# A change to a kernel

A Trainium2 kernel in raw Bass. Each change is traced through the code before it is run; then its result is given, and at the end why.

## The inputs

From the reference program:

~~~python
kernel_name = 'mk_gnn_ffn_d1_gnn_r8_42f988'
_drawn_inputs = setup_inputs
def setup_inputs(seed: int=0):
    np.random.seed(seed)
    _w = jnp.asarray
    def _rec_inputs():
        import jax
        import jax.numpy as jnp
        _gk = jax.random.key(seed)
        x = -0.0006008 + 1.001 * jax.random.normal(jax.random.fold_in(_gk, 1), (6250, 256), jnp.float32)
        src = jax.random.randint(jax.random.fold_in(_gk, 2), (100000,), 0, 6250, jnp.int32)
        dst = jax.random.randint(jax.random.fold_in(_gk, 3), (100000,), 0, 6250, jnp.int32)
        _o = jnp.argsort(dst, stable=True)
        src = src[_o]
        dst = dst[_o]
        return (x, src, dst)
    x, src, dst = _rec_inputs()
    def _L0_gnn_setup():
        import jax, jax.numpy as jnp
        import numpy as np
        N_NODES = 1250
        key = jax.random.key(seed)
        k1, k2, k3, k4 = jax.random.split(key, 4)
        h = jax.random.normal(k1, (N_NODES, 256), dtype=jnp.float32)
        edge_index = jax.random.randint(k2, (2, 40000), 0, N_NODES, dtype=jnp.int64)
        W = jax.random.normal(k3, (256, 512), dtype=jnp.float32) * (1.0 / np.sqrt(512.0))
        b = jax.random.normal(k4, (256,), dtype=jnp.float32) * 0.01
        return {'h': h, 'edge_index': edge_index, 'W': W, 'b': b}
    _L0_gnn_all = _L0_gnn_setup()
    _L0_gnn_in = {k: v for k, v in _L0_gnn_all.items() if k in ('W', 'b')}
    del _L0_gnn_all
    def _L0_ffn_setup():
        import jax, jax.numpy as jnp
        import numpy as np
        E = 8
        K = 2
        D = 256
        H = 512
        DOUT = 256
        EPS = 1e-05
        key = jax.random.key(seed)
        ks = jax.random.split(key, 9)
        s = 0.02
        return {'x': jax.random.normal(ks[0], (4, 1024, D), jnp.float32), 'gamma': 1.0 + 0.05 * jax.random.normal(ks[1], (D,), jnp.float32), 'beta': 0.05 * jax.random.normal(ks[2], (D,), jnp.float32), 'Wr': 0.01 * jax.random.normal(ks[3], (D, E), jnp.float32), 'br': jnp.zeros((E,), jnp.float32), 'W1': s * jax.random.normal(ks[4], (E, D, H), jnp.float32), 'b1': s * jax.random.normal(ks[5], (E, H), jnp.float32), 'W2': s * jax.random.normal(ks[6], (E, H, DOUT), jnp.float32), 'b2': s * jax.random.normal(ks[7], (E, DOUT), jnp.float32)}
    _L0_ffn_all = _L0_ffn_setup()
    _L0_ffn_in = {k: v for k, v in _L0_ffn_all.items() if k in ('gamma', 'beta', 'Wr', 'br', 'W1', 'b1', 'W2', 'b2')}
    del _L0_ffn_all
    return {'x': x, 'src': src, 'dst': dst, 'L0_gnn_W': _L0_gnn_in['W'], 'L0_gnn_b': _L0_gnn_in['b'], 'L0_ffn_gamma': _L0_ffn_in['gamma'], 'L0_ffn_beta': _L0_ffn_in['beta'], 'L0_ffn_Wr': _L0_ffn_in['Wr'], 'L0_ffn_br': _L0_ffn_in['br'], 'L0_ffn_W1': _L0_ffn_in['W1'], 'L0_ffn_b1': _L0_ffn_in['b1'], 'L0_ffn_W2': _L0_ffn_in['W2'], 'L0_ffn_b2': _L0_ffn_in['b2']}
def setup_inputs(seed=0):
    import zlib
    import numpy as np
    out = dict(_drawn_inputs(seed))
    spreads = {'L0_ffn_br': (0.0, 0.1)}
    factors = {'L0_gnn_b': 7.441,
     'L0_ffn_gamma': 7.443,
     'L0_ffn_beta': 6.444,
     'L0_ffn_b1': 8.0,
     'L0_ffn_b2': 5.237}
    for name, (base, spread) in spreads.items():
        noise = np.random.default_rng([zlib.crc32(name.encode()), seed]).standard_normal(out[name].shape)
        drawn = base * np.exp(spread * noise) if base else spread * noise
        out[name] = jnp.asarray(drawn.astype(out[name].dtype))
    for name, factor in factors.items():
        out[name] = (out[name] * factor).astype(out[name].dtype)
    return out
~~~

## The kernel

This version passes the check below. Parts that the changes do not touch are left out, as marked.

~~~python
import concourse.bass as bass
from concourse import mybir
F32 = mybir.dt.float32
BF16 = mybir.dt.bfloat16
I32 = mybir.dt.int32
U32 = mybir.dt.uint32
ALU = mybir.AluOpType
ACT = mybir.ActivationFunctionType
AX_X = mybir.AxisListType.X
ds = bass.ds
P = 128
EPS = 1e-5
class Signal:
    def __init__(self, nc, name):
        self.sem = nc.alloc_semaphore(name)
    def up(self, instruction):
        instruction.then_inc(self.sem, 1)
    def wait(self, engine, item=0):
        if item >= 0:
            engine.wait_ge(self.sem, item + 1)
class Own:
    def __init__(self, nc, name, engine):
        self.sem, self.engine, self.count = nc.alloc_semaphore(name), engine, 0
    def up(self, instruction):
        instruction.then_inc(self.sem, 1)
        self.count += 1
    def settle(self):
        self.engine.wait_ge(self.sem, self.count)
    def then(self, instruction):
        self.up(instruction)
        self.settle()
def build(nc, x, src, dst, gnn_w, gnn_b, gamma, beta, wr, br, w1, b1, w2, b2, out):
    pe, dve, act, pool, sp = nc.tensor, nc.vector, nc.scalar, nc.gpsimd, nc.sync
    N, D = x.shape
    (E,) = src.shape
    X, _, H = w1.shape
    DO = w2.shape[2]
    DC, HC = D // P, H // P
    NT = -(-N // P)
    ET = -(-E // P)
    TAIL = N - (NT - 1) * P
    LB = 7
    NLB = NT // LB
    assert NT == LB * NLB and D == 256 and DO == D and H == 512 and X == 8
    SPR = 17
    STEPS = ET + NT - 1
# ... lines 47 to 58 stand in the diff
    FULL_FS = FIRSTS - (FG - 1) * FS
    assert FS <= P and 0 < FULL_FS <= FS and NT + 1 <= P
    TABLE = ET + 1
    FULL_ROWS, REST = E // P, E % P
    assert FULL_ROWS == ET - 1 and REST
    NOWHERE = 2 * NT * P
    WHOLE = 512 // SPR * SPR
    GW = D + 1
    BANKS = 3
# ... lines 68 to 71 left out
    SIZES = [6, 6, 6, 5, 5, 5, 4, 3, 3, 2, 2, 1, 1]
    BATCHES = [(sum(SIZES[:b]), sum(SIZES[:b + 1])) for b in range(len(SIZES))]
    BM = max(hi - lo for lo, hi in BATCHES)
    NB = len(BATCHES)
# ... lines 76 to 83 left out
    UPTO = [0] + [max(0, -(-(2 * P * hi - SHORT) // P)) for _, hi in BATCHES[:-1]] + [ALL_TILES]
    JB = max(UPTO[b + 1] - UPTO[b] for b in range(NB))
    LISTED = [sum(-(-(UPTO[a + 1] - UPTO[a]) // 4) * 4 for a in range(b)) for b in range(NB + 1)]
# ... lines 87 to 89 left out
    def sb(name, shape, dt=F32):
        return nc.alloc_sbuf_tensor(name, shape, dt)
    def sem(name):
        return nc.alloc_semaphore(name)
    h_rows = nc.dram_tensor("h_rows", (NT * P, D), F32).ap()
    x_rows = nc.dram_tensor("x_rows", (NT * P, D), F32).ap()
    comb = nc.dram_tensor("comb", (TABLE, 2 * P), I32).ap()
    queue = nc.dram_tensor("queue", (QROWS, ROW), F32).ap()
    def at(base, offset, *shape):
        n = 1
        for s in shape:
            n *= s
        v = base[:, offset:offset + n]
        if len(shape) == 2:
            v = v.rearrange("p (a b) -> p a b", a=shape[0])
# ... lines 105 to 118 stand in the diff
    pair_t = sb("pair_t", [P, 2 * D])
    xn_t = sb("xn_t", [P, D])
# ... lines 121 to 134 stand in the diff
    served = sb("served", [P, X + 1])
    small = sb("small", [P, 6, BM])
    u1, sd2, rr, nm, dif, half = (small[:, n, :] for n in range(6))
# ... lines 138 to 143 left out
    place = sb("place", [P, 2, BM])
    place_i = sb("place_i", [P, 2, 2, BM], I32)
# ... lines 146 to 150 left out
    off_i, ew_i = sb("off_i", [P, QT], I32), sb("ew_i", [P, QT], I32)
    wcol = sb("wcol", [P, YB])
    tok_idx = sb("tok_idx", [P, YB, 2], I32)
    out_halves = out.rearrange("n (h d) -> (n h) d", h=2)
    pslot_i = sb("pslot_i", [1, X], I32)
    zcol = sb("zcol", [P, 1])
    padrow = sb("padrow", [P, ROW])
    pcol_i, step_i, qbase_i, e_idx = sb("pcol_i", [P, 1], I32), sb("step_i", [P, GB], I32), sb("qbase_i", [P, X], I32), sb("e_idx", [P, GB], I32)
    bound = sb("bound", [P, 2])
    xall, o = at(region, 0, NT, D)
    hst = [None, None]
# ... lines 162 to 167 stand in the diff
    fst_i, o = at(wflat, 0, FG)
# ... lines 169 to 178 stand in the diff
    tab_i, o = at(eflat, 0, GB, 2 * P)
    tab_f, o = at(eflat, o, GB, 2 * P)
    tab_i = tab_i.bitcast(I32)
    pflat = pay[:, :, :, :].rearrange("p a b c -> p (a b c)")
    wg_sb, o = at(pflat, 0, 2, 2 * D)
    pad_d, o = at(pflat, o, P)
    pad_s, o = at(pflat, o, P)
    rstd, o = at(pflat, o, NT)
    nmr, o = at(pflat, o, NT)
    sd, o = at(pflat, o, NLB, LB)
    mvh, o = at(pflat, o, NLB * LB, 2)
    diag, o = at(pflat, o, NT)
    less, o = at(pflat, o, NT)
    order, o = at(pflat, o, NT)
    counts, o = at(pflat, o, 2)
# ... lines 194 to 199 stand in the diff
    step_col, o = at(pflat, o, GB)
    w128, o = at(pflat, o, GB)
    e_col, o = at(pflat, o, GB)
    pad_d, pad_s = pad_d.bitcast(I32), pad_s.bitcast(I32)
    assert o <= 2 * BM * ROW
    grow, o = at(wflat, 0, RING, GW)
    hot, o = at(wflat, o, SPR, P)
# ... lines 207 to 217 left out
    psum = [nc.alloc_psum_tensor(f"psum{n}", [P, 512], F32) for n in range(8)]
    STEP_BANKS, PAIR, ROUTE, TURN, HID, COUNT = psum[0:3], psum[3], psum[4], psum[5], psum[6], psum[7]
    s_fst, s_dst, s_src, s_pads, s_gw, s_small, s_tail = (sem(n) for n in ("s_fst", "s_dst", "s_src", "s_pads", "s_gw", "s_small", "s_tail"))
    s_x = [sem(f"s_x{b}") for b in range(NLB)]
    s_hst = [sem("s_hst0"), sem("s_hst1")]
    s_tab, s_xrows, s_w1, s_w2 = sem("s_tab"), sem("s_xrows"), sem("s_w1"), sem("s_w2")
    got = [sem(f"got{k}") for k in range(RING)]
    s_own = sem("s_own")
    s_out = [sem(f"s_out{b}") for b in range(NB)]
    s_sent = [sem(f"s_sent{b}") for b in range(NB)]
# ... lines 228 to 235 stand in the diff
    dst_f, src_f, dst_t, src_t, rel_up, srcs_up, ring_ones, acc_zero = (
        Signal(nc, n) for n in ("dst_f", "src_f", "dst_t", "src_t", "rel_up", "srcs_up", "ring_ones", "acc_zero"))
    summed, added, hot_up = Signal(nc, "summed"), Signal(nc, "added"), Signal(nc, "hot_up")
    deg_up, agg_up, pair_up, pair_cp, prod_up, x1_up = (Signal(nc, n) for n in ("deg_up", "agg_up", "pair_up", "pair_cp", "prod_up", "x1_up"))
    var_up, sd_up, rr_up, xn_up = (Signal(nc, n) for n in ("var_up", "sd_up", "rr_up", "xn_up"))
    lt_up, lt_cp, lg_up, dif_up, ex_up, both_up, rank_up, rank_cp, place_up, total_up, list_up = (
        Signal(nc, n) for n in ("lt_up", "lt_cp", "lg_up", "dif_up", "ex_up", "both_up", "rank_up", "rank_cp", "place_up", "total_up", "list_up"))
    beta_up, br_mm, b1_mm, b1_up, b1_t, b1_cp, w1_up, wr_up, padrow_up, zeros_up = (
        Signal(nc, n) for n in ("beta_up", "br_mm", "b1_mm", "b1_up", "b1_t", "b1_cp", "w1_up", "wr_up", "padrow_up", "zeros_up"))
# ... lines 245 to 263 stand in the diff
    LISTS = [t + 7 for t in CHOICE]
    SCATTER = [t + AHEAD if t + AHEAD < STEPS else max(t + 3, STEPS) for t in PLACES]
    begin_at = []
    for b in range(NB):
        t = SCATTER[b] + 2 * size(b) + 7 if SCATTER[b] < STEPS else max(PLACES[b] + 8, STEPS + 5)
        for j in range(UPTO[b], UPTO[b + 1]):
            if begin_at:
                t = max(t, begin_at[-1] + (PACE if begin_at[-1] + PACE < STEPS else 3))
# ... lines 272 to 315 left out
    def sync_head():
        for b in range(NLB):
            if b == 1:
                pads_up.wait(sp)
# ... lines 320 to 323 left out
            t0, t1 = b * LB, min((b + 1) * LB, NT - 1)
            sp.dma_start(xall[:, t0:t1, :], x[t0 * P:t1 * P, :].rearrange("(t p) d -> p t d", p=P)).then_inc(s_x[b], 16)
        tail_up.wait(sp)
        sp.dma_start(xall[0:TAIL, NT - 1, :], x[(NT - 1) * P:N, :]).then_inc(s_tail, 16)
        for b in range(NLB):
# ... lines 329 to 352 stand in the diff
                row = sp.value_load(base_row[0:1, r:r + 1], min_val=0, max_val=(NT - 1) * P)
                sp.dma_start(own[:, 0, :], h_rows[ds(row, P), :]).then_inc(s_own, 16)
                sp.dma_start(own[:, 1, :], x_rows[ds(row, P), :]).then_inc(s_own, 16)
            for r in ends(t - 9):
                x1_up.wait(sp, r)
                row = sp.value_load(base_row[0:1, r:r + 1], min_val=0, max_val=(NT - 1) * P)
                b = next(b for b in range(NB) if r < BATCHES[b][1])
                sp.dma_start(out[ds(row, P), :], acc[:, r, 0:D]).then_inc(s_out[b], 16)
# ... lines 361 to 363 left out
            if t == LISTS[NB - 2] + 2:
# ... lines 365 to 367 left out
                for g in starts:
                    row = sp.snap(g, donate=True, min_val=0, max_val=IDLE - 2 * P)
                    sp.dma_start(queue[ds(row, 2 * P), :].rearrange("(a p) d -> p a d", p=P),
                                 padrow[:, :].unsqueeze(1).broadcast_to([P, 2, ROW])).then_inc(s_pad, 16)
            for j in begins(t + FETCH):
                h, b = j % 2, batch_of(j)
                if j in UPTO:
                    list_up.wait(sp, b)
                    sp.wait_ge(s_sent[b], 16 * 2 * (BATCHES[b][1] - BATCHES[b][0]))
# ... lines 377 to 381 left out
                sp.dma_start(qrow[h], queue[ds(row, P), :]).then_inc(s_row[h], 16)
        landed(sp, ALL_TILES - 1)
        for b, (lo, hi) in enumerate(BATCHES):
            sp.wait_ge(s_out[b], 16 * (hi - lo))
    def scalar_head():
        firsts = dst[P:E:P]
        act.dma_start(fst_i[0:FS, 0:FG - 1], firsts[0:(FG - 1) * FS].rearrange("(g p) -> p g", p=FS), allow_slow_non_contiguous=True).then_inc(s_fst, 16)
        pads_up.wait(act, 1)
        act.dma_start(fst_i[0:FULL_FS, FG - 1:FG], firsts[(FG - 1) * FS:FIRSTS].unsqueeze(1), allow_slow_non_contiguous=True).then_inc(s_fst, 16)
        full = FULL_ROWS * P
        act.dma_start(comb[0:FULL_ROWS, 0:P], dst[0:full].rearrange("(a b) -> a b", b=P)).then_inc(s_dst, 16)
        act.dma_start(comb[0:FULL_ROWS, P:2 * P], src[0:full].rearrange("(a b) -> a b", b=P)).then_inc(s_src, 16)
# ... lines 394 to 404 stand in the diff
            ln_up.wait(act, b)
            if b >= 2:
                act.wait_ge(s_hst[b % 2], 16 * (b // 2))
            for j in range(LB):
# ... lines 409 to 420 stand in the diff
            for r in ends(t - 1):
                deg_up.wait(act, r)
                agg_up.up(act.activation(acc[:, r, 0:D], acc[:, r, 0:D], ACT.Identity, scale=rdeg[:, r:r + 1]))
            for r in ends(t - 4):
# ... lines 425 to 436 stand in the diff
                cols = slice(lo - BATCHES[b][0], hi - BATCHES[b][0])
                var_up.wait(act, g)
                sd_up.up(act.activation(sd2[:, cols], u1[:, cols], ACT.Sqrt))
            for g in closes(t - 12):
                b, lo, hi = GROUPS[g]
# ... lines 442 to 444 left out
                for r in range(lo, hi):
                    n = r - BATCHES[b][0]
                    xn_up.up(act.activation(pay[:, b % 2, n, 0:D], acc[:, r, 0:D], ACT.Identity, bias=nm[:, n:n + 1], scale=rr[:, n:n + 1]))
            for r in logits_at(t):
# ... lines 449 to 455 stand in the diff
                    continue
                dif_up.wait(act, b)
                n = BATCHES[b][1] - BATCHES[b][0]
                ex_up.up(act.activation(half[:, 0:n], dif[:, 0:n], ACT.Tanh, scale=0.5))
            for j in begins(t):
# ... lines 461 to 469 left out
                xt_up.up(act.copy(xt[j % 2], turned(j)[:, 0:D]))
            for j in begins(t - 3):
# ... lines 472 to 474 left out
                for k in range(HC):
                    i = act.activation(gel[j % 2][:, k * P:(k + 1) * P], hidden(j)[:, k * P:(k + 1) * P], ACT.Gelu, bias=b1_col[:, ds(e + k * X, 1)])
                gel_up.up(i)
            for j in results(t - 2):
# ... lines 479 to 488 stand in the diff
        pool.wait_ge(s_pads, 16 * 6)
        for g in range(GB):
            pool.indirect_dma_start(tab_i[0:GS, g, :], None, comb, bass.IndirectOffsetOnAxis(e_idx[0:GS, g:g + 1], 0)).then_inc(s_tab, 16)
    def gpsimd_stream():
        pool.wait_ge(s_hst[0], 16 * ((NLB + 1) // 2))
        pool.wait_ge(s_hst[1], 16 * (NLB // 2))
# ... lines 495 to 504 stand in the diff
                        if n == 0:
                            place_up.wait(pool, b)
                            if b == NB - 1:
                                pool.wait_ge(s_pad, 16 * (X + 1))
                        pool.indirect_dma_start(queue, bass.IndirectOffsetOnAxis(place_i[:, b % 2, n % 2, n // 2:n // 2 + 1], 0),
                                                pay[:, b % 2, n // 2, :], None).then_inc(s_sent[b], 16)
# ... lines 511 to 517 stand in the diff
                if j < WHOLE_ROWS:
                    landed(pool, j - 1)
                    pool.indirect_dma_start(out, bass.IndirectOffsetOnAxis(tok_idx[:, j % YB, 0:1], 0), ysb[j % YB], None,
                                            compute_op=ALU.add).then_inc(s_add, 16)
                else:
                    if j == WHOLE_ROWS:
                        landed(pool, j - 1)
                    for side in range(2):
                        if j > WHOLE_ROWS:
                            pool.wait_ge(s_half[side], 16 * (j - WHOLE_ROWS))
                        pool.indirect_dma_start(out_halves, bass.IndirectOffsetOnAxis(tok_idx[:, j % YB, side:side + 1], 0),
                                                ysb[j % YB][:, side * P:(side + 1) * P], None, compute_op=ALU.add).then_inc(s_half[side], 16)
    def tensor_head():
        consts_up.wait(pe)
        fst_up.wait(pe)
        for side in range(2):
# ... lines 534 to 539 stand in the diff
        ranked.up(pe.matmul(psum[3][0:NT, 0:2], less[0:NT, 0:NT], counts[0:NT, 0:2], start=True, stop=True))
        pe.wait_ge(s_gw, 16)
        for c in range(2 * DC):
            for o_ in range(2):
                i = pe.transpose(psum[4 + c // 2][:, (c % 2) * D + o_ * P:(c % 2) * D + (o_ + 1) * P],
                                 wg_sb[:, o_, c * P:(c + 1) * P], ident[:, :])
# ... lines 546 to 555 stand in the diff
        for g in range(GB):
            dst_f.wait(pe, g)
            i = pe.transpose(psum[4 + g // 4][:, (g % 4) * GS:(g % 4 + 1) * GS], tab_f[0:GS, g, 0:P], ident[0:GS, 0:GS])
            if g in (3, GB - 1):
                dst_t.up(i)
        for g in range(GB):
            src_f.wait(pe, g)
            i = pe.transpose(psum[6 + g // 4][:, (g % 4) * GS:(g % 4 + 1) * GS], tab_f[0:GS, g, P:2 * P], ident[0:GS, 0:GS])
            if g in (3, GB - 1):
# ... lines 565 to 581 stand in the diff
                x1_up.wait(pe, r - 1)
                for c in range(DC):
                    pe.transpose(PAIR[:, c * P:(c + 1) * P], own[:, 0, c * P:(c + 1) * P], ident[:, :])
                for c in range(DC):
                    i = pe.transpose(PAIR[:, D + c * P:D + (c + 1) * P], acc[:, r, c * P:(c + 1) * P], ident[:, :])
                pair_up.up(i)
            for r in ends(t - 6):
# ... lines 589 to 609 stand in the diff
                b1_t.up(i)
            for r in logits_at(t):
# ... lines 612 to 614 left out
                if r == BATCHES[b][0]:
                    rank_cp.wait(pe, b - 1)
                    wr_up.wait(pe)
                for c in range(DC):
                    i = pe.transpose(ROUTE[:, c * P:(c + 1) * P], pay[:, b % 2, r - BATCHES[b][0], c * P:(c + 1) * P], ident[:, :])
# ... lines 620 to 648 left out
            for j in begins(t):
# ... lines 650 to 652 left out
                if begin_at[j] >= STEPS:
                    added.wait(pe, STEPS - 1)
# ... lines 655 to 691 left out
    def vector_head():
# ... lines 693 to 699 left out
        iotas.wait(dve)
        dve.tensor_copy(iota[:, :], iota_i[:, 0:P])
        dve.tensor_copy(step_col[:, :], step_i[:, :])
        d_own.then(dve.tensor_copy(pcol[:, :], pcol_i[:, :]))
        dve.tensor_scalar(bound[:, 0:1], pcol[:, :], float(P), None, ALU.mult)
        dve.tensor_scalar(bound[:, 1:2], pcol[:, :], float(P), float(P), ALU.mult, ALU.add)
        dve.tensor_scalar(tri_b[:, :], iota[:, :], pcol[:, 0:1], None, ALU.is_gt)
        i = dve.tensor_scalar(ident[:, :], iota[:, :], pcol[:, 0:1], None, ALU.is_equal)
        d_own.up(i)
        consts_up.up(dve.memset(zcol[:, :], 0.0))
        dve.tensor_scalar(bounds[:, :], iota[:, 0:NT + 1], float(P), None, ALU.mult)
        dve.wait_ge(s_fst, 32)
# ... lines 712 to 722 stand in the diff
        spread.wait(dve, 1)
# ... lines 724 to 732 stand in the diff
        d_own.then(dve.tensor_scalar(ind_a[0:NT, :], iota_f[0:NT, :], start_rank[0:NT, 0:1], None, ALU.is_ge))
        ind_up.up(dve.scalar_tensor_tensor(ind[0:NT, :], iota_f[0:NT, :], end_col[0:NT, 0:1], ind_a[0:NT, :], ALU.is_lt, ALU.mult))
        tile_stats(2)
        placed.wait(dve, 0)
        placed_cols = psum[6][0:GS, 0:2 * GB].rearrange("p (g c) -> p c g", c=2)
        dve.tensor_copy(w128[0:GS, :], placed_cols[:, 1, :])
        d_own.then(dve.tensor_tensor(e_col[0:GS, :], placed_cols[:, 0, :], step_col[0:GS, :], ALU.add))
        eidx_up.up(dve.tensor_scalar(e_idx[0:GS, :], e_col[0:GS, :], float(ET), None, ALU.min))
        tile_stats(3)
        placed.wait(dve, 1)
        lines = WHOLE // SPR
# ... lines 744 to 749 stand in the diff
        wgt_t.wait(dve)
        for g in range(DC):
            i = dve.tensor_copy(wgt[:, 2 * g:2 * g + 2, :].rearrange("p a b -> p (a b)"), psum[4 + g][:, :])
        wgt_up.up(i)
        tile_stats(5)
        dve.wait_ge(s_tab, 16 * GB)
        for g in range(GB):
            dst_f.up(dve.tensor_scalar(tab_f[0:GS, g, 0:P], tab_i[0:GS, g, 0:P], w128[0:GS, g:g + 1], None, ALU.subtract))
# ... lines 758 to 760 left out
        for part, (lo, hi) in enumerate(((0, 4), (4, GB))):
            dst_t.wait(dve, part)
            i = dve.tensor_copy(rel[:, lo * GS:hi * GS], psum[4 + part][:, 0:(hi - lo) * GS])
        d_own.up(i)
        for part, (lo, hi) in enumerate(((0, 4), (4, GB))):
# ... lines 766 to 771 stand in the diff
        hot_up.up(dve.tensor_tensor(hot[:, k0:k0 + n, :], COUNT[:, 0:P].unsqueeze(1).broadcast_to([P, n, P]),
                                    rel[:, first:first + n].unsqueeze(2).broadcast_to([P, n, P]), ALU.is_equal))
    def route_choice(b):
        lo, hi = BATCHES[b]
        n = hi - lo
        lg_up.wait(dve, hi - 1)
        d_own.then(dve.tensor_tensor(lg[:, 0:n, :], ROUTE[:, D:D + n * X].rearrange("p (a b) -> p a b", a=n),
                                     br_bc[:, :].unsqueeze(1).broadcast_to([P, n, X]), ALU.add))
# ... lines 780 to 793 left out
    def route_places(b):
        lo, hi = BATCHES[b]
        n = hi - lo
        ex_up.wait(dve, b)
        rows = pay[:, b % 2, 0:n, :]
# ... lines 799 to 815 left out
    def tile_list(b):
        n, first, last = UPTO[b + 1] - UPTO[b], LISTED[b], b == NB - 1
# ... lines 818 to 847 left out
    def vector_stream():
# ... lines 849 to 852 left out
        padrow_up.up(dve.tensor_scalar(padrow[:, D:D + 1], pcol[:, :], float(N), None, ALU.add))
# ... lines 854 to 856 left out
        dve.tensor_scalar(trash[:, 1, :], valid[:, :], -1.0, 1.0, ALU.mult, ALU.add)
        d_own.then(dve.tensor_scalar(bound[:, 0:1], pcol[:, :], float(TRASH), None, ALU.add))
        d_own.then(dve.tensor_scalar(trash[:, 0, :], trash[:, 1, :], bound[:, 0:1], None, ALU.mult))
        d_own.then(dve.scalar_tensor_tensor(trash[:, 1, :], trash[:, 1, :], float(P), trash[:, 0, :], ALU.mult, ALU.add))
        acc_zero.wait(dve)
        d_own.then(dve.tensor_copy(COUNT[:, 0:P], iota[:, :]))
# ... lines 863 to 870 stand in the diff
                    dve.load(slot_of, slot_row[0:1, r:r + 1, 0:SPR].rearrange("p a k -> p (a k)"))
                    summed.wait(dve, t - 1)
                    one_hot(HALF, SPR - HALF, t + HALF)
                slot = dve.snap(slot_of[k], donate=True, min_val=0, max_val=NT - 1)
                sums = acc[:, ds(slot, 1), :].rearrange("p a c -> p (a c)")
                summed.wait(dve, t)
                added.wait(dve, t - 1)
                added.up(dve.tensor_tensor(sums, sums, STEP_BANKS[t % BANKS][:, 0:GW], ALU.add))
                if k == HALF - 1 and r + 1 < NT:
                    one_hot(0, HALF, (r + 1) * SPR)
# ... lines 881 to 884 left out
            for r in ends(t - 8):
                prod_up.wait(dve, r)
# ... lines 887 to 891 left out
            for g in closes(t - 9):
                b, lo, hi = GROUPS[g]
# ... lines 894 to 896 left out
            for g in closes(t - 11):
                b, lo, hi = GROUPS[g]
                cols = slice(lo - BATCHES[b][0], hi - BATCHES[b][0])
                sd_up.wait(dve, g)
                xn_up.wait(dve, BATCHES[b][0] - 1)
                d_own.then(dve.reciprocal(rr[:, cols], sd2[:, cols]))
                rr_up.up(dve.scalar_tensor_tensor(nm[:, cols], mv[:, lo:hi, 0], -1.0, rr[:, cols], ALU.mult, ALU.mult))
            if t == 30:
                dve.wait_ge(s_small, 16 * 5)
                d_own.then(dve.memset(beta_at[:, :, :], 0.0))
                for c in range(DC):
                    i = dve.tensor_copy(beta_at[:, c, 0:X * X:X + 1], bet[:, c:c + 1].broadcast_to([P, X]))
                beta_up.up(i)
            if t == 87:
                br_mm.wait(dve)
                dve.tensor_copy(br_bc[:, :], TURN[:, 0:X])
# ... lines 913 to 919 stand in the diff
            for b in range(NB):
                if t == CHOICE[b]:
# ... lines 922 to 957 left out
def kernel(**inputs):
# ... lines 959 to 969 left out
    rows = (-(-n // P) + 1) * P
# ... lines 971 to 974 left out
~~~

## The check

Each version is built for the chip and then run in the instruction-level simulator with its race detector on. The run must end, and the outputs must be finite and agree with the reference within bounds. A version can fail by a data race, a semaphore race, a deadlock, NaN or inf, wrong values, a read of memory that it has not written, or a refusal by the build. The simulator fills memory that was never written with NaN and refuses most reads of bytes that still belong to an earlier tile.

## Change 1, to the kernel above

~~~diff
--- before.py
+++ after.py
@@ -47,12 +47,15 @@
     CELLS = SPR * NT
     assert CELLS - SPR < STEPS <= CELLS
     RING = SPR
-    EARLY = 7
     HALF = 9
     LINE = 20
-    GB = 7
-    GS = CELLS // GB
-    assert GS * GB == CELLS and GS <= P
+    SHARED = NT - 1
+    BOTH = 2 * SHARED
+    TCELLS = CELLS + SHARED
+    GB = 8
+    GS = -(-TCELLS // GB)
+    LAST = GB - 1
+    assert BOTH <= GS <= P and LAST * GS <= CELLS
     FIRSTS = ET - 1
     FG = 7
     FS = -(-FIRSTS // FG)
@@ -105,14 +108,19 @@
         if len(shape) == 3:
             v = v.rearrange("p (a b c) -> p a b c", a=shape[0], b=shape[1])
         return v, offset + n
-    slot_row = sb("slot_row", [1, NT, LINE], I32)
+    singles = sb("singles", [65, NT, LINE], I32)
+    slot_row = singles[0:1, :, :]
+    gb_row = singles[32:33, :, :].rearrange("p r k -> p (r k)").bitcast(F32)[:, 0:D]
+    br_row = singles[64:65, :, :].rearrange("p r k -> p (r k)").bitcast(F32)[:, 0:X]
     region = sb("region", [P, X * DC * H + X * HC * DO])
     acc = sb("acc", [P, NT, GW])
     work = sb("work", [P, RING * GW + SPR * P])
     expert_buf = sb("expert_buf", [P, 2 * (ROW + D + H) + DC * H + YB * DO])
     pay = sb("pay", [P, 2, BM, ROW])
-    rel = sb("rel", [P, CELLS], BF16)
-    srcs = sb("srcs", [P, CELLS], I32)
+    rel = sb("rel", [P, GB * GS], BF16)
+    srcs = sb("srcs", [P, GB * GS], I32)
+    at_row = sb("at_row", [1, -(-BOTH // SPR), LINE], I32)
+    new_b = sb("new_b", [P, 1], BF16)
     b2_bc = sb("b2_bc", [P, X, DO])
     wgt = sb("wgt", [P, 2 * DC, D])
     own = sb("own", [P, 2, D])
@@ -121,14 +129,13 @@
     ident, ones, iota = sb("ident", [P, P]), sb("ones", [P, P]), sb("iota", [P, P])
     tri_b, ones_b = sb("tri_b", [P, P], BF16), sb("ones_b", [P, P], BF16)
     pcol = sb("pcol", [P, 1])
-    gb_row = sb("gb_row", [1, D])
-    base_row = sb("base_row", [1, NT], I32)
+    base_row = slot_row[:, :, SPR]
     tok, valid = sb("tok", [P, NT]), sb("valid", [P, NT])
     trash = sb("trash", [P, 2, NT])
     mv = sb("mv", [P, NT, 2])
     stats = sb("stats", [P, LB, 6])
     rdeg = sb("rdeg", [P, NT])
-    wr_sb, br_row, br_bc = sb("wr_sb", [P, DC, X]), sb("br_row", [1, X]), sb("br_bc", [P, X])
+    wr_sb, br_bc = sb("wr_sb", [P, DC, X]), sb("br_bc", [P, X])
     gam, bet = sb("gam", [P, DC]), sb("bet", [P, DC])
     b1_col = sb("b1_col", [P, HC * X])
     carry, qbase = sb("carry", [P, X]), sb("qbase", [P, X])
@@ -162,6 +169,8 @@
     hst[0], o = at(region, o, LB, D)
     hst[1], o = at(region, o, LB, D)
     assert o <= X * DC * H + X * HC * DO
+    shared, o = at(region, 0, SHARED, GW)
+    assert o <= NT * D
     w1_sb, o = at(region, 0, X, DC, H)
     w2_sb, o = at(region, o, X, HC, DO)
     wflat = work[:, :]
@@ -169,10 +178,14 @@
     fst_f, o = at(wflat, o, FG)
     bounds, o = at(wflat, o, NT + 1)
     under, o = at(wflat, o, FG, NT + 1)
-    iota_i, o = at(wflat, o, CELLS)
-    iota_f, o = at(wflat, o, CELLS)
-    ind_a, o = at(wflat, o, CELLS)
-    ind, o = at(wflat, o, CELLS)
+    iota_i, o = at(wflat, o, GB * GS)
+    iota_f, o = at(wflat, o, GB * GS)
+    ind_a, o = at(wflat, o, GB * GS)
+    ind, o = at(wflat, o, GB * GS)
+    ind_open, o = at(wflat, o, GS)
+    ind_close, o = at(wflat, o, GS)
+    ind_tile, o = at(wflat, o, GS)
+    at_f, o = at(wflat, o, BOTH)
     assert o <= RING * GW + SPR * P
     fst_i, iota_i = fst_i.bitcast(I32), iota_i.bitcast(I32)
     eflat = expert_buf[:, :]
@@ -194,6 +207,15 @@
     lohi, o = at(pflat, o, 2)
     start_rank, o = at(pflat, o, 2)
     coef, o = at(pflat, o, 2)
+    coef_open, o = at(pflat, o, 2)
+    coef_close, o = at(pflat, o, 2)
+    coef_tile, o = at(pflat, o, 2)
+    new, o = at(pflat, o, 1)
+    before, o = at(pflat, o, 2)
+    where, o = at(pflat, o, 3)
+    shared_col, o = at(pflat, o, 1)
+    edge, o = at(pflat, o, 1)
+    low, o = at(pflat, o, 1)
     sort_key, o = at(pflat, o, 1)
     rank48, o = at(pflat, o, 1)
     end_col, o = at(pflat, o, 1)
@@ -228,8 +250,8 @@
     s_pad, s_zero, s_b1 = sem("s_pad"), sem("s_zero"), sem("s_b1")
     s_row = [sem("s_row0"), sem("s_row1")]
     s_add, s_half = sem("s_add"), [sem("s_half0"), sem("s_half1")]
-    iotas, pads_up, tail_up, consts_up, fst_up, diag_up, less_up, ind_up, coef_up = (
-        Signal(nc, n) for n in ("iotas", "pads_up", "tail_up", "consts_up", "fst_up", "diag_up", "less_up", "ind_up", "coef_up"))
+    iotas, pads_up, tail_up, consts_up, fst_up, diag_up, less_up, ind_up, new_up, before_up = (
+        Signal(nc, n) for n in ("iotas", "pads_up", "tail_up", "consts_up", "fst_up", "diag_up", "less_up", "ind_up", "new_up", "before_up"))
     spread, wgt_t, ranked, placed = (Signal(nc, n) for n in ("spread", "wgt_t", "ranked", "placed"))
     eidx_up, rows_up, wgt_up, step_cols = (Signal(nc, n) for n in ("eidx_up", "rows_up", "wgt_up", "step_cols"))
     ln_var, ln_sd, ln_up, h_up = (Signal(nc, n) for n in ("ln_var", "ln_sd", "ln_up", "h_up"))
@@ -245,19 +267,25 @@
     qt_up, xt_up, w1c_up, hid_up, gel_up, y_up, row_up, yb_up, ys_up = (
         Signal(nc, n) for n in ("qt_up", "xt_up", "w1c_up", "hid_up", "gel_up", "y_up", "row_up", "yb_up", "ys_up"))
     d_own, a_own, g_own = Own(nc, "d_own", dve), Own(nc, "a_own", act), Own(nc, "g_own", pool)
+    def upto(n):
+        return BOTH + n * (STEPS - BOTH) // NT
     def ends(t):
-        return [r for r in range(NT) if (r + 1) * STEPS // NT - 1 == t]
+        return [r for r in range(NT) if upto(r + 1) - 1 == t]
+    def gathered(t):
+        return t - SHARED if t >= BOTH else t // 2 if t % 2 == 0 else None
+    def place_of(g):
+        return shared[:, g, :] if g < SHARED else grow[:, (g - SHARED) % RING, :]
     def slot_batch(r):
         return next(b for b in range(NB) if r < BATCHES[b][1])
     GROUPS = [g for b, (lo, hi) in enumerate(BATCHES) for g in ((b, lo, hi - 1), (b, hi - 1, hi)) if g[1] < g[2]]
     def closes(t):
-        return [g for g, (_, _, hi) in enumerate(GROUPS) if hi * STEPS // NT - 1 == t]
+        return [g for g, (_, _, hi) in enumerate(GROUPS) if upto(hi) - 1 == t]
     def logits_at(t):
-        return [r for _, lo, hi in GROUPS for r in range(lo, hi) if hi * STEPS // NT - 1 + 13 + 2 * (r - lo) == t]
+        return [r for _, lo, hi in GROUPS for r in range(lo, hi) if upto(hi) - 1 + 13 + 2 * (r - lo) == t]
     def size(b):
         return BATCHES[b][1] - BATCHES[b][0]
     def after(b, n):
-        return BATCHES[b][1] * STEPS // NT - 1 + n
+        return upto(BATCHES[b][1]) - 1 + n
     CHOICE = [after(b, 16) for b in range(NB)]
     RANKS = [t + 2 for t in CHOICE]
     PLACES = [t + 4 for t in CHOICE]
@@ -329,24 +357,28 @@
             h_up.wait(sp, b)
             sp.dma_start(h_rows[b * LB * P:(b + 1) * LB * P, :].rearrange("(t p) d -> p t d", p=P), hst[b % 2]).then_inc(s_hst[b % 2], 16)
         for b in range(NLB):
-            sp.dma_start(x_rows[b * LB * P:(b + 1) * LB * P, :].rearrange("(t p) d -> p t d", p=P), xall[:, b * LB:(b + 1) * LB, :]).then_inc(s_xrows, 16)
+            rows = slice(b * LB * P, min((b + 1) * LB * P, N))
+            sp.dma_start(x_rows[rows, :], x[rows, :]).then_inc(s_xrows, 16)
     def sync_stream():
         rows_up.wait(sp)
         src_t.wait(sp, 1)
         sp.dma_start(b1_sb, b1).then_inc(s_b1, 16)
         zeros_up.wait(sp)
         sp.dma_start(out[NT * P:NT * P + P, :], xn_t[:, :]).then_inc(s_zero, 16)
+        sp.dma_start(x_rows[N:NT * P, :], xn_t[0:NT * P - N, :]).then_inc(s_zero, 16)
         for t in range(-1, END):
             if t == -1:
                 sp.wait_ge(s_xrows, 16 * NLB)
+                sp.wait_ge(s_zero, 32)
                 sp.wait_ge(s_hst[0], 16 * ((NLB + 1) // 2))
                 sp.wait_ge(s_hst[1], 16 * (NLB // 2))
             for e in range(X):
-                if t == 12 + 6 * e:
+                if t == BOTH + 1 + 5 * e:
+                    summed.wait(sp, BOTH - 1)
                     sp.dma_start(w1_sb[:, e, :, :], w1[e].rearrange("(c p) h -> p c h", p=P)).then_inc(s_w1, 16)
-                if t == 64 + 6 * e:
+                if t == BOTH + 46 + 5 * e:
                     sp.dma_start(w2_sb[:, e, :, :], w2[e].rearrange("(k p) o -> p k o", p=P)).then_inc(s_w2, 16)
-            if t == 114:
+            if t == 30:
                 sp.dma_start(b2_bc[:, :, :], b2.unsqueeze(0).broadcast_to([P, X, DO])).then_inc(s_w2, 16)
             for r in [0] if t == -1 else [q + 1 for q in ends(t - 9) if q + 1 < NT]:
                 x1_up.wait(sp, r - 1)
@@ -394,11 +426,11 @@
         act.dma_start(comb[FULL_ROWS:ET, 0:REST], dst[full:E].unsqueeze(0)).then_inc(s_pads, 16)
         act.dma_start(comb[FULL_ROWS:ET, P:P + REST], src[full:E].unsqueeze(0)).then_inc(s_pads, 16)
         act.dma_start(wg_sb, gnn_w.rearrange("(o p) i -> p o i", p=P)).then_inc(s_gw, 16)
-        act.dma_start(gb_row[:, :], gnn_b.unsqueeze(0)).then_inc(s_small, 16)
+        act.dma_start(gb_row, gnn_b.unsqueeze(0)).then_inc(s_small, 16)
         act.dma_start(gam[:, :], gamma.rearrange("(c p) -> p c", p=P), allow_slow_non_contiguous=True).then_inc(s_small, 16)
         act.dma_start(bet[:, :], beta.rearrange("(c p) -> p c", p=P), allow_slow_non_contiguous=True).then_inc(s_small, 16)
         act.dma_start(wr_sb[:, :, :], wr.rearrange("(c p) e -> p c e", p=P)).then_inc(s_small, 16)
-        act.dma_start(br_row[:, :], br.unsqueeze(0)).then_inc(s_small, 16)
+        act.dma_start(br_row, br.unsqueeze(0)).then_inc(s_small, 16)
         for b in range(NLB):
             ln_var.wait(act, b)
             ln_sd.up(act.activation(sd[:, b, :], sd[:, b, :], ACT.Sqrt))
@@ -409,12 +441,10 @@
                 t = b * LB + j
                 i = act.activation(hst[b % 2][:, j, :], xall[:, t, :], ACT.Identity, bias=nmr[:, t:t + 1], scale=rstd[:, t:t + 1])
             h_up.up(i)
-            if b == NLB - 2:
+            if b == NLB - 3:
                 act.wait_ge(s_tab, 16 * GB)
                 for g in range(GB):
                     src_f.up(act.copy(tab_f[0:GS, g, P:2 * P], tab_i[0:GS, g, P:2 * P]))
-        for lo, hi in ((0, EARLY), (EARLY, NT)):
-            acc_zero.up(act.copy(acc[:, lo:hi, :], zcol[:, 0:1].unsqueeze(1).broadcast_to([P, hi - lo, GW])))
     def scalar_stream():
         expert = {}
         for t in range(END):
@@ -425,12 +455,12 @@
                 pair_up.wait(act, r)
                 prod_up.wait(act, r - 1)
                 pair_cp.up(act.copy(pair_t[:, :], PAIR[:, :]))
-            if t == 105:
+            if t == 168:
                 b1_t.wait(act)
                 b1_cp.up(act.copy(b1_col[:, :], HID[:, 0:HC * X]))
-            if 106 <= t < 106 + 3 * X and t % 3 == 106 % 3:
+            if 169 <= t < 169 + 3 * X and t % 3 == 169 % 3:
                 for c in range(DC):
-                    i = act.activation(w1_sb[:, (t - 106) // 3, c, :], w1_sb[:, (t - 106) // 3, c, :], ACT.Identity, scale=gam[:, c:c + 1])
+                    i = act.activation(w1_sb[:, (t - 169) // 3, c, :], w1_sb[:, (t - 169) // 3, c, :], ACT.Identity, scale=gam[:, c:c + 1])
                 w1_up.up(i)
             for g in closes(t - 10):
                 b, lo, hi = GROUPS[g]
@@ -449,7 +479,7 @@
                 lt_up.wait(act, r)
                 lg_up.wait(act, r - 1)
                 if r == 0:
-                    act.wait_ge(s_zero, 16)
+                    act.wait_ge(s_zero, 32)
                 lt_cp.up(act.copy(xn_t[:, :], ROUTE[:, 0:D]))
             for b in range(NB):
                 if CHOICE[b] + 1 != t:
@@ -479,10 +509,11 @@
                 yb_up.wait(act, j)
                 ys_up.up(act.activation(ysb[j % YB], ysb[j % YB], ACT.Identity, scale=wcol[:, j % YB:j % YB + 1]))
     def gpsimd_head():
-        pool.iota(iota_i, [[1, CELLS]], channel_multiplier=0)
+        pool.iota(iota_i, [[1, GB * GS]], channel_multiplier=0)
         pool.iota(pcol_i[:, :], [[0, 1]], channel_multiplier=1)
         pool.iota(step_i[:, :], [[GS, GB]], channel_multiplier=1)
         iotas.up(pool.iota(qbase_i[:, :], [[QUEUE, X]], channel_multiplier=0))
+        acc_zero.up(pool.memset(acc[:, :, :], 0.0))
         eidx_up.wait(pool)
         pool.wait_ge(s_dst, 16)
         pool.wait_ge(s_src, 16)
@@ -495,10 +526,15 @@
         srcs_up.wait(pool)
         dst_t.wait(pool)
         for t in range(END):
-            if t < STEPS:
-                summed.wait(pool, t - RING)
-                pool.indirect_dma_start(grow[:, t % RING, 0:D], None, h_rows,
-                                        bass.IndirectOffsetOnAxis(srcs[:, t:t + 1], 0)).then_inc(got[t % RING], 16)
+            g = gathered(t) if t < STEPS else None
+            if g is not None:
+                if g >= RING:
+                    pool.wait_ge(got[g % RING], 16 * (g // RING))
+                if g >= SHARED + RING:
+                    summed.wait(pool, t - RING)
+                cell_of = CELLS + g if g < SHARED else t
+                pool.indirect_dma_start(place_of(g)[:, 0:D], None, h_rows,
+                                        bass.IndirectOffsetOnAxis(srcs[:, cell_of:cell_of + 1], 0)).then_inc(got[g % RING], 16)
             for b in range(NB):
                 for n in range(2 * size(b)):
                     if t == SCATTER[b] + n:
@@ -511,7 +547,7 @@
             for j in [i for i in range(ALL_TILES) if SENT_AT[i] == t]:
                 b = batch_of(j)
                 if j in UPTO:
-                    pool.wait_ge(s_zero, 16)
+                    pool.wait_ge(s_zero, 32)
                     for a in range(b + 1):
                         pool.wait_ge(s_out[a], 16 * (BATCHES[a][1] - BATCHES[a][0]))
                 ys_up.wait(pool, j)
@@ -534,6 +570,9 @@
             for g in range(FG):
                 i = pe.matmul(psum[0][0:NT, side:side + 1], under[0:FS, g, side:side + NT], ones[0:FS, 0:1], start=(g == 0), stop=(g == FG - 1))
         spread.up(i)
+        new_up.wait(pe)
+        pe.matmul(psum[7][0:NT, 0:1], tri_b[0:NT, 0:NT], new_b[0:NT, :], start=True, stop=True)
+        before_up.up(pe.matmul(psum[7][0:NT, 1:2], ones_b[0:NT, 0:NT], new_b[0:NT, :], start=True, stop=True))
         diag_up.wait(pe)
         spread.up(pe.matmul(psum[2][0:NT, 0:NT], ones[0:NT, 0:NT], diag[0:NT, 0:NT], start=True, stop=True))
         less_up.wait(pe)
@@ -546,10 +585,21 @@
         wgt_t.up(i)
         ind_up.wait(pe)
         for g in range(GB):
-            i = pe.matmul(psum[6][0:GS, 2 * g:2 * g + 2], ind[0:NT, g * GS:(g + 1) * GS], coef[0:NT, :], start=True, stop=True)
+            cells, part = slice(2 * g, 2 * g + 2), ind[0:NT, g * GS:(g + 1) * GS]
+            i = pe.matmul(psum[6][0:GS, cells], part, coef[0:NT, :], start=True, stop=(0 < g < LAST))
+            if g == 0:
+                pe.matmul(psum[6][0:GS, cells], ind_open[0:NT, :], coef_open[0:NT, :], start=False, stop=False)
+                i = pe.matmul(psum[6][0:GS, cells], ind_close[0:NT, :], coef_close[0:NT, :], start=False, stop=True)
+            if g == LAST:
+                i = pe.matmul(psum[6][0:GS, cells], ind_tile[0:NT, :], coef_tile[0:NT, :], start=False, stop=True)
         placed.up(i)
-        pe.matmul(psum[0][0:1, 0:WHOLE], rank48[0:NT, 0:1], ind[0:NT, 0:WHOLE], start=True, stop=True)
+        pe.matmul(psum[0][0:1, 0:WHOLE], rank48[0:NT, 0:1], ind[0:NT, 0:WHOLE], start=True, stop=False)
+        pe.matmul(psum[0][0:1, 0:GS], rank48[0:NT, 0:1], ind_open[0:NT, :], start=False, stop=False)
+        pe.matmul(psum[0][0:1, 0:GS], rank48[0:NT, 0:1], ind_close[0:NT, :], start=False, stop=True)
         pe.matmul(psum[1][0:1, 0:CELLS - WHOLE], rank48[0:NT, 0:1], ind[0:NT, WHOLE:CELLS], start=True, stop=True)
+        pe.matmul(psum[2][0:1, 0:BOTH], shared_col[0:NT, 0:1], ind[0:NT, 0:BOTH], start=True, stop=False)
+        pe.matmul(psum[2][0:1, 0:BOTH], pcol[0:NT, 0:1], ind_open[0:NT, 0:BOTH], start=False, stop=False)
+        pe.matmul(psum[2][0:1, 0:BOTH], pcol[0:NT, 0:1], ind_close[0:NT, 0:BOTH], start=False, stop=True)
         placed.up(pe.matmul(psum[7][:, 0:NT], coef[0:NT, 1:2].broadcast_to([NT, P]), order[0:NT, 0:NT], start=True, stop=True))
         wgt_up.wait(pe)
         rows_up.wait(pe)
@@ -565,17 +615,27 @@
                 src_t.up(i)
     def tensor_stream():
         expert = {}
+        rows_up.wait(pe)
         ring_ones.wait(pe)
         srcs_up.wait(pe)
         pe.wait_ge(s_small, 16 * 5)
         for t in range(END):
             if t < STEPS:
                 r, k = divmod(t, SPR)
-                pe.wait_ge(got[t % RING], 16 * (t // RING + 1))
+                g = gathered(t)
+                if g is not None:
+                    pe.wait_ge(got[g % RING], 16 * (g // RING + 1))
+                if t < BOTH:
+                    if k == 0:
+                        places = [pe.alloc_register(f"place{r}_{q}") for q in range(min(SPR, BOTH - t))]
+                        pe.load(places, at_row[0:1, r:r + 1, 0:len(places)].rearrange("p a k -> p (a k)"))
+                    rows = shared[:, ds(pe.snap(places[k], donate=True, min_val=0, max_val=SHARED - 1), 1), :].rearrange("p a c -> p (a c)")
+                else:
+                    rows = place_of(g)
                 if k in (0, HALF):
                     hot_up.wait(pe, 2 * r + (k == HALF))
                 added.wait(pe, t - BANKS)
-                summed.up(pe.matmul(STEP_BANKS[t % BANKS][:, 0:GW], hot[:, k, :], grow[:, t % RING, :], start=True, stop=True))
+                summed.up(pe.matmul(STEP_BANKS[t % BANKS][:, 0:GW], hot[:, k, :], rows, start=True, stop=True))
             for r in ends(t - 3):
                 agg_up.wait(pe, r)
                 pe.wait_ge(s_own, 32 * (r + 1))
@@ -589,21 +649,21 @@
                 pair_cp.wait(pe, r)
                 for c in range(2 * DC):
                     pe.matmul(PAIR[:, 0:D], pair_t[:, c * P:(c + 1) * P], wgt[:, c, :], start=(c == 0), stop=False)
-                prod_up.up(pe.matmul(PAIR[:, 0:D], ones[0:1, :], gb_row[0:1, :], start=False, stop=True))
+                prod_up.up(pe.matmul(PAIR[:, 0:D], ones[32:33, :], gb_row, start=False, stop=True))
             if t == 85:
                 beta_up.wait(pe)
                 for c in range(DC):
                     pe.matmul(TURN[:, 0:X], bet[:, c:c + 1].broadcast_to([P, P]), wr_sb[:, c, :], start=(c == 0), stop=False)
-                br_mm.up(pe.matmul(TURN[:, 0:X], ones[0:1, :], br_row[0:1, :], start=False, stop=True))
-            if 87 <= t < 87 + X:
-                e = t - 87
+                br_mm.up(pe.matmul(TURN[:, 0:X], ones[64:65, :], br_row, start=False, stop=True))
+            if 150 <= t < 150 + X:
+                e = t - 150
                 pe.wait_ge(s_w1, 16 * X)
                 for c in range(DC):
                     i = pe.matmul(HID[0:X, :], beta_at[:, c, e * X:(e + 1) * X], w1_sb[:, e, c, :],
                                   start=(e == 0 and c == 0), stop=(e == X - 1 and c == DC - 1))
                 if e == X - 1:
                     b1_mm.up(i)
-            if t == 101:
+            if t == 164:
                 b1_up.wait(pe)
                 for k in range(HC):
                     i = pe.transpose(HID[:, k * X:(k + 1) * X], b1_sb[:, k * P:(k + 1) * P], ident[0:X, 0:X])
@@ -712,11 +772,21 @@
         d_own.then(dve.tensor_copy(fst_f[0:FS, :], fst_i[0:FS, :]))
         fst_up.up(dve.tensor_tensor(under[0:FS, :, :], bounds[0:FS, :].unsqueeze(1).broadcast_to([FS, FG, NT + 1]),
                                     fst_f[0:FS, :].unsqueeze(2).broadcast_to([FS, FG, NT + 1]), ALU.is_gt))
-        dve.tensor_copy(iota_f, iota_i)
+        dve.tensor_copy(iota_f[:, 0:CELLS], iota_i[:, 0:CELLS])
+        dve.tensor_scalar(iota_f[:, CELLS:GB * GS], iota_i[:, CELLS:GB * GS], float(SHARED - CELLS), None, ALU.add)
+        d_own.then(dve.tensor_scalar(edge[:, :], pcol[:, :], float(CELLS - LAST * GS), float(SHARED - CELLS), ALU.is_ge, ALU.mult))
+        dve.memset(shared_col[:, :], float(SHARED))
+        d_own.then(dve.tensor_tensor(step_col[:, LAST:GB], step_col[:, LAST:GB], edge[:, :], ALU.add))
+        dve.tensor_scalar(where[:, 0:1], pcol[:, :], 0.0, None, ALU.is_equal)
+        d_own.up(dve.tensor_scalar(where[:, 1:2], pcol[:, :], float(SHARED), None, ALU.is_equal))
         spread.wait(dve, 0)
         d_own.then(dve.tensor_copy(lohi[0:NT, :], psum[0][0:NT, 0:2]))
-        d_own.then(dve.tensor_tensor(counts[0:NT, 0:1], lohi[0:NT, 1:2], lohi[0:NT, 0:1], ALU.subtract))
-        d_own.then(dve.tensor_scalar(counts[0:NT, 0:1], counts[0:NT, 0:1], 1.0, None, ALU.add))
+        d_own.then(dve.tensor_tensor(low[0:NT, :], lohi[0:NT, 0:1], where[0:NT, 0:1], ALU.subtract))
+        d_own.then(dve.tensor_tensor(new[0:NT, :], lohi[0:NT, 1:2], low[0:NT, :], ALU.is_gt))
+        new_up.up(dve.scalar_tensor_tensor(new_b[0:NT, :], pcol[0:NT, :], float(SHARED), new[0:NT, :], ALU.is_lt, ALU.mult))
+        d_own.then(dve.tensor_tensor(counts[0:NT, 0:1], lohi[0:NT, 1:2], where[0:NT, 1:2], ALU.add))
+        d_own.then(dve.tensor_tensor(counts[0:NT, 0:1], counts[0:NT, 0:1], low[0:NT, :], ALU.subtract))
+        d_own.then(dve.tensor_scalar(counts[0:NT, 0:1], counts[0:NT, 0:1], -1.0, 0.0, ALU.add, ALU.max))
         d_own.then(dve.scalar_tensor_tensor(sort_key[0:NT, :], counts[0:NT, 0:1], 64.0, pcol[0:NT, :], ALU.mult, ALU.add))
         diag_up.up(dve.tensor_scalar(diag[0:NT, 0:NT], ident[0:NT, 0:NT], sort_key[0:NT, 0:1], None, ALU.mult))
         tile_stats(0)
@@ -724,9 +794,25 @@
         less_up.up(dve.tensor_scalar(less[0:NT, 0:NT], psum[2][0:NT, 0:NT], sort_key[0:NT, 0:1], None, ALU.is_gt))
         tile_stats(1)
         ranked.wait(dve)
-        d_own.then(dve.tensor_copy(start_rank[0:NT, :], psum[3][0:NT, 0:2]))
-        dve.tensor_tensor(coef[0:NT, 0:1], lohi[0:NT, 0:1], start_rank[0:NT, 0:1], ALU.subtract)
-        dve.tensor_copy(coef[0:NT, 1:2], bound[0:NT, 0:1])
+        before_up.wait(dve)
+        d_own.then(dve.tensor_copy(before[0:NT, :], psum[7][0:NT, 0:2]))
+        dve.tensor_copy(start_rank[0:NT, 1:2], psum[3][0:NT, 1:2])
+        d_own.then(dve.scalar_tensor_tensor(start_rank[0:NT, 0:1], before[0:NT, 1:2], float(SHARED), psum[3][0:NT, 0:1], ALU.add, ALU.add))
+        for c in (coef, coef_open, coef_close, coef_tile):
+            dve.tensor_copy(c[0:NT, 1:2], bound[0:NT, 0:1])
+        dve.scalar_tensor_tensor(where[0:NT, 0:1], before[0:NT, 0:1], -1.0, pcol[0:NT, :], ALU.add, ALU.add)
+        d_own.then(dve.tensor_tensor(where[0:NT, 2:3], before[0:NT, 0:1], new_b[0:NT, :], ALU.add))
+        dve.scalar_tensor_tensor(where[0:NT, 1:2], where[0:NT, 2:3], -1.0, pcol[0:NT, :], ALU.add, ALU.add)
+        d_own.then(dve.tensor_scalar(where[0:NT, 2:3], where[0:NT, 2:3], float(SHARED - 1), None, ALU.add))
+        dve.tensor_tensor(coef_open[0:NT, 0:1], lohi[0:NT, 0:1], where[0:NT, 0:1], ALU.subtract)
+        dve.tensor_tensor(coef_close[0:NT, 0:1], lohi[0:NT, 1:2], where[0:NT, 1:2], ALU.subtract)
+        dve.tensor_tensor(coef_tile[0:NT, 0:1], lohi[0:NT, 1:2], where[0:NT, 2:3], ALU.subtract)
+        dve.tensor_scalar(ind_open[0:NT, :], iota_f[0:NT, 0:GS], where[0:NT, 0:1], None, ALU.is_equal)
+        dve.scalar_tensor_tensor(ind_close[0:NT, :], iota_f[0:NT, 0:GS], where[0:NT, 1:2], new_b[0:NT, :].broadcast_to([NT, GS]), ALU.is_equal, ALU.mult)
+        first = CELLS - LAST * GS
+        dve.memset(ind_tile[0:NT, 0:first], 0.0)
+        dve.scalar_tensor_tensor(ind_tile[0:NT, first:GS], iota_f[0:NT, CELLS:GB * GS], where[0:NT, 2:3], new_b[0:NT, :].broadcast_to([NT, GS - first]), ALU.is_equal, ALU.mult)
+        dve.scalar_tensor_tensor(coef[0:NT, 0:1], low[0:NT, :], 1.0, start_rank[0:NT, 0:1], ALU.add, ALU.subtract)
         dve.tensor_scalar(rank48[0:NT, :], start_rank[0:NT, 1:2], float(1 - NT), None, ALU.add)
         dve.tensor_scalar(order[0:NT, 0:NT], iota[0:NT, 0:NT], start_rank[0:NT, 1:2], None, ALU.is_equal)
         dve.tensor_tensor(end_col[0:NT, :], start_rank[0:NT, 0:1], counts[0:NT, 0:1], ALU.add)
@@ -744,6 +830,10 @@
         dve.tensor_scalar(slot_row[0:1, 0:lines, 0:SPR], psum[0][0:1, 0:WHOLE].rearrange("p (r k) -> p r k", k=SPR), float(NT - 1), None, ALU.add)
         dve.tensor_scalar(slot_row[0:1, lines:NT, 0:SPR], psum[1][0:1, 0:CELLS - WHOLE].rearrange("p (r k) -> p r k", k=SPR), float(NT - 1), None, ALU.add)
         dve.tensor_copy(base_row[0:1, :], psum[7][0:1, 0:NT])
+        d_own.then(dve.tensor_tensor(at_f[0:1, :], iota_f[0:1, 0:BOTH], psum[2][0:1, 0:BOTH], ALU.subtract))
+        whole = BOTH // SPR
+        dve.tensor_copy(at_row[0:1, 0:whole, 0:SPR], at_f[0:1, 0:whole * SPR].rearrange("p (r k) -> p r k", k=SPR))
+        dve.tensor_copy(at_row[0:1, whole:whole + 1, 0:BOTH - whole * SPR], at_f[0:1, whole * SPR:BOTH].unsqueeze(1))
         d_own.then(dve.tensor_scalar(tok[:, :], psum[7][:, 0:NT], pcol[:, 0:1], None, ALU.add))
         rows_up.up(dve.tensor_scalar(valid[:, :], tok[:, :], float(N), None, ALU.is_lt))
         tile_stats(4)
@@ -766,6 +856,8 @@
             src_t.wait(dve, part)
             i = dve.tensor_copy(srcs[:, lo * GS:hi * GS], psum[6 + part][:, 0:(hi - lo) * GS])
         srcs_up.up(i)
+        h_up.wait(dve, NLB - 1)
+        dve.memset(shared[:, :, D:GW], 1.0)
         ring_ones.up(dve.memset(grow[:, :, D:GW], 1.0))
         d_own.settle()
     def one_hot(k0, n, first):
@@ -863,8 +955,6 @@
         one_hot(0, HALF, 0)
         for t in range(END):
             r, k = divmod(t, SPR)
-            if t == EARLY:
-                acc_zero.wait(dve, 1)
             if t < STEPS:
                 if k == 0:
                     slot_of = [dve.alloc_register(f"slot{r}_{q}") for q in range(SPR)]
@@ -913,7 +1003,7 @@
                 for c in range(DC):
                     i = dve.tensor_scalar(wr_sb[:, c, :], wr_sb[:, c, :], gam[:, c:c + 1], None, ALU.mult)
                 wr_up.up(i)
-            if t == 97:
+            if t == 160:
                 b1_mm.wait(dve)
                 dve.wait_ge(s_b1, 16)
                 b1_up.up(dve.tensor_tensor(b1_sb, b1_sb, HID[0:X, :], ALU.add))
~~~

### Trace

1. Hunks in order.
   - Constants: `SHARED`=48, `BOTH`=96, `TCELLS`=881, `GB`=8, `GS`=111, `LAST`=7.
   - Tensors: `singles` holds `slot_row`, `gb_row` (partition 32) and `br_row` (64); `base_row` is column 17 of `slot_row`. `at_row` and `new_b` are new; `rel` and `srcs` have 888 columns.
   - `shared` lies over `xall`; head scratch grows in `wflat` and `pflat`.
   - `new_up` and `before_up` are added. `upto`, `gathered` and `place_of` reschedule the steps.
   - SP: `x_rows` comes from `x`, a zero tail makes `s_zero` 32, and weight loads move.
   - ACT: `src_f` is earlier, the `acc` zeroing leaves, b1 work moves.
   - Pool: zeroes `acc`, gathers by `g`. PE: new head matmuls in psum 0, 2, 6, 7 and a register-chosen moving operand. DVE: open, close and tile indicators.

2. Sizes. CELLS=833, STEPS=830, 8*111=888, 7*111=777<=833. `wflat` head: 7+7+50+350=414, four of 888 give 3966, three of 111 give 4299, plus 96 gives 4395; the limit is 17*257+17*128=6545. `shared` is 48*257=12336<=12544. SBUF growth is under 1 KiB (`at_row` 480 B, `rel` 110, `srcs` 220), against about 1.2 KiB of removed rows. `tab_i` and `tab_f` now take 4096 words of `expert_buf`, whose size 2*(ROW+768)+1024+256*YB depends on `ROW` and `YB`, set in lines left out; it cannot be formed.

3. Is the cell algebra right? `lohi` of block r gives the tiles holding its two boundaries. `low` is lo, or -1 for r=0; counts = hi+(r==48)-low-1, so r=0 counts tiles 0..hi-1, a middle block low+1..hi-1, and r=48 low+1..hi. Interior total is 782-48=734, and 96+734=830=STEPS. `tri_b` is 1 where column > row, so `before[:,0]`=r and `before[:,1]`=48, and `start_rank` begins at 48+48=96. Open cell: r-1+r=2r-1 (r=0 gives -1, no match; r=48 gives 95). Close cell: r+1-1+r=2r, masked by `new_b` at r=48. Tile cell: r+1+47=48+r, and `iota_f` at 833+g is 48+g. These agree.

4. Do interior indicators leak into tile cells? They need `iota_f`>=96; tile cells carry 48..95. Only padding cells 881..887 carry 96..102, and no step or gather uses them. `step_col` in part 7 is 777+p, less 785 for p>=56, so cell 833+g becomes 48+g, and with `coef_tile` = hi-(48+r) it lands on tile hi. Cells 830..832 clamp to 782, the pad row. Closed.

5. Which place does each step read? `at_f` is iota minus the block number: step 2r gives r, step 2r-1 gives r-1. `at_row` stores 5 lines of 17 and one of 11, matching the register loads at t=0,17,...,85. Is it written before `pe.load`? The copies precede the DVE instruction carrying `rows_up` and `rows_up.wait(pe)` opens the stream.

6. Do gather counts line up? t=0,2,..,94 gives g=0..47; t=96 gives 48; t=829 gives 781. PE waits `got[g % 17]` for 16*(g//17+1); an odd early step reuses a place whose wait has passed. Pool waits for 16*(g//17) before the next increment of that semaphore, so two gathers never fill one wait. Ring reuse begins at g=65, t=113, with `summed` of t-17, exactly the previous reader of that slot. Closed.

7. Can `shared` collide with `xall`? Pool first waits for all `s_hst`, which follow ACT's reads; the DVE memset of column 256 follows `h_up.wait(dve, NLB - 1)`, and `ring_ones` carries it to PE. The old DMA read of `xall` into `x_rows` is gone. Weights over `shared` start at SP t=97 behind `summed.wait(sp, BOTH - 1)`, and PE had waited every shared gather by then. The w2 range also covers `hst`, settled at t=-1. Closed by those waits.

8. PSUM in the head. psum[7] holds `before`; DVE copies it before `ind_up`, and PE overwrites it only after `ind_up`. psum[2] is read for `less` before its reuse likewise. In psum[6] the g=0 and g=7 groups finish before the next start; the Trainium skill's PSUM page says a first matmul clears bits, not data, so earlier columns stand. psum[0..2] return to the steps after `rows_up` and `ring_ones`, later than DVE's reads.

9. DVE neighbours. `where[:,2:3]` is overwritten after `where[:,1:2]` reads it. That is write after read, and the VectorE page says a following op does not start until the pipe empties. Its readers come after `d_own.then`. `ind_open`, `ind_close` and the coefs precede `ind_up` in order. Each stt has at most one PSUM input.

10. Row operands at partitions 32 and 64: `ones[32:33]` with `gb_row`, `ones[64:65]` with `br_row`. Starts match and are legal row positions. The matmuls of that group before them span all 128 rows, so does row tile 32 collide? MATMULs complete in program order by the tensor page; the preceding full-array matmul uses these rows too.

11. Zero tail and `acc`. `x_rows` gets rows 0..6249 from `x`, 6250..6271 from 22 rows of `xn_t`; ACT waits 32 before rewriting `xn_t`, SP before the first `own`, Pool before adds. `acc_zero` is now one Pool memset; DVE's remaining item-0 wait covers all of `acc`, so the dropped `EARLY` wait loses nothing.

12. Deadlock and late work? ACT at b=4 waits `s_tab`, fed by `eidx_up`, which precedes `tile_stats(3)`; no cycle appears. Rank order is ascending, so prefix counts fit `upto(n)`=96+n*734//49. b1: PE 150..157, DVE 160, PE 164, ACT 168, scaling through 190. First places fall at 184+20=204, and expert tiles later. w1's last load is SP t=132, before 150. `own` for the next block is issued 9 after an end and used about 18 after.

13. Weighing: no printed line fails. The riskiest new access is the register-selected read of `shared` against gathers and weight loads; the `got` waits and `summed.wait(sp, BOTH - 1)` close it. The residue is the unseen size of `expert_buf` and hidden users of retimed signals. The forecast is a pass.

Verdict before the run: it passes the check (chance of passing: 77 in 100).

### Result

The version passed the check.

## Why change 1 passed

A near version failed with a data race:

~~~text
RaceCondition: Single-core race (core 0)
READ(pay) without proper synchronization with prior op WRITE(pay) which is DVE instruction #21, but this READ is only synchronized with DVE instructions through #17.
Prior Instruction I-324 : DVE TensorScalarPtr out=[dt.float32@pay_set+1693:[[3120, 128], [1, 1]]] in=[dt.float32@pcol_set:[[1, 128], [1, 1]], 56, -785] op0=AluOpType.is_ge reverse0=False op1=AluOpType.mult reverse1=False apply_transpose=False is_tensor_scalar_addr=False is_scalar_tensor_tensor=False is_tensor_tensor_scan=False negate_second_output=False 
[cut]
~~~

From that version to this one:

~~~diff
--- before.py
+++ after.py
@@ -775,5 +775,5 @@
         dve.tensor_copy(iota_f[:, 0:CELLS], iota_i[:, 0:CELLS])
         dve.tensor_scalar(iota_f[:, CELLS:GB * GS], iota_i[:, CELLS:GB * GS], float(SHARED - CELLS), None, ALU.add)
-        dve.tensor_scalar(edge[:, :], pcol[:, :], float(CELLS - LAST * GS), float(SHARED - CELLS), ALU.is_ge, ALU.mult)
+        d_own.then(dve.tensor_scalar(edge[:, :], pcol[:, :], float(CELLS - LAST * GS), float(SHARED - CELLS), ALU.is_ge, ALU.mult))
         dve.memset(shared_col[:, :], float(SHARED))
         d_own.then(dve.tensor_tensor(step_col[:, LAST:GB], step_col[:, LAST:GB], edge[:, :], ALU.add))
~~~

The place nearest to breaking is the per-partition `edge` column. `edge` turns `step_col`'s last part into tile-cell numbers: cells from 833 on, which is row 56 of part 7, lose 785. It is written by one DVE instruction and read by another on the same queue:

`d_own.then(dve.tensor_scalar(edge[:, :], ...))`, then `dve.memset(shared_col...)`, then `step_col[:, LAST:GB]` plus `edge[:, :]`.

`then` adds an increment to the write and waits for the full count, so the add starts after `edge` has landed. The near version had the same write bare. Its message names that write: `is_ge` with 56, `mult` with -785, in `pay`, where `edge` lies. It is DVE instruction #21, and the read is synchronized only through #17. The reader's line is cut; it is likely the `step_col` add.

The deciding rule comes from the message and the VectorE page: program order on DVE does not make a read after write safe. The page also reports that one intervening DVE op removes the stale read it measured, and the `memset` stands between here. The checker still refuses the pair; harm on a chip was not run.

The trace in hindsight. The forecast was right, but no step closed the decisive pair. Step 4 used the result of `edge` ("`step_col` in part 7 is 777+p, less 785 for p>=56"); its numbers recount correctly, but no wait was named. Step 9 took the DVE neighbours and looked only at `where`, the indicators and the coefficients. It also gave half of the VectorE page's rule: that page adds that a next op which is not held starts earlier. The other recounted figures, such as 830 steps, 4395 of 6545 words and t=204, stand.

Steps 2 and 13 left the size of `expert_buf` open because the lines are left out; the pass settles that it fits and that retimed signals satisfied the checker.

To carry over. When a change adds a small per-partition column that the same VectorE queue writes and soon reads, find the semaphore wait between the two; neither program order nor an unrelated instruction in between satisfies this checker.
